# Attention probabilities: transposing them once before the high/low split, and building the stacked operand's low rows by on-chip DMA

A Trainium2 kernel in raw Bass, reviewed for correctness before it was run.

## The reference

~~~python
import numpy as np
import jax
import jax.numpy as jnp
def _softmax(x, axis=-1):
    return jax.nn.softmax(x, axis=axis)
def _gelu(x):
    return jax.nn.gelu(x, approximate=True)
def _silu(x):
    return jax.nn.silu(x)
def _sigmoid(x):
    return jax.nn.sigmoid(x)
def _layernorm(x, axis=-1, eps=1e-05):
    m = jnp.mean(x, axis=axis, keepdims=True)
    v = jnp.var(x, axis=axis, keepdims=True)
    return (x - m) / jnp.sqrt(v + eps)
def _scatter_add(tgt, idx, src, axis=0):
    return tgt.at[idx].add(src)
def _segment_sum(src, seg, n):
    return jax.ops.segment_sum(src, seg, n)
kernel_name = 'mk_xattn_ffn_d1_seqx_r2_4c7ecb'
def setup_inputs(seed: int=0):
    np.random.seed(seed)
    _w = jnp.asarray
    def _rec_inputs():
        import jax
        import jax.numpy as jnp
        _rk = jax.random.key(seed)
        x = 7.22e-05 + 1 * jax.random.normal(jax.random.fold_in(_rk, 1), (16, 512, 512), jnp.float32)
        _lenS = 512 - jax.random.randint(jax.random.fold_in(_rk, 7), (16,), 0, max(1, 512 // 4) + 1, jnp.int32)
        _lenS2 = 77 - jax.random.randint(jax.random.fold_in(_rk, 8), (16,), 0, max(1, 77 // 4) + 1, jnp.int32)
        _ctx_1024P = jax.random.normal(jax.random.fold_in(_rk, 11), (16, 16, 512), jnp.float32)
        _ctx_1024c = jax.random.dirichlet(jax.random.fold_in(_rk, 511), 0.3 * jnp.ones((16,), jnp.float32), (16, 77))
        _ctx_1024t = jnp.einsum('bsk,bkd->bsd', _ctx_1024c, _ctx_1024P)
        _ctx_1024t = _ctx_1024t * jax.lax.rsqrt(jnp.mean(jnp.square(_ctx_1024t)) + 1e-12) * 0.953939
        ctx_1024 = -0.000514642 + 1.00011 * (_ctx_1024t + 0.3 * jax.random.normal(jax.random.fold_in(_rk, 611), (16, 77, 512), jnp.float32))
        return (x, ctx_1024)
    x, ctx_1024 = _rec_inputs()
    def _L0_xattn_setup():
        import jax, jax.numpy as jnp
        import numpy as np
        B, L_ENC, L_DEC, D = (16, 256, 128, 512)
        key = jax.random.key(seed)
        k1, k2, k3, k4, k5, k6 = jax.random.split(key, 6)
        encoder_hc = jax.random.normal(k1, (B, L_ENC, D), dtype=jnp.float32)
        decoder_hq = jax.random.normal(k2, (B, L_DEC, D), dtype=jnp.float32)
        w_sim = jax.random.normal(k3, (3 * D,), dtype=jnp.float32) * 0.02
        b_sim = jax.random.normal(k4, (1,), dtype=jnp.float32) * 0.02
        W_qv = jax.random.normal(k5, (4 * D, D), dtype=jnp.float32) * 0.02
        b_qv = jax.random.normal(k6, (D,), dtype=jnp.float32) * 0.02
        return {'encoder_hc': encoder_hc, 'decoder_hq': decoder_hq, 'w_sim': w_sim, 'b_sim': b_sim, 'W_qv': W_qv, 'b_qv': b_qv}
    _L0_xattn_all = _L0_xattn_setup()
    _L0_xattn_in = {k: v for k, v in _L0_xattn_all.items() if k in ('w_sim', 'b_sim', 'W_qv', 'b_qv')}
    del _L0_xattn_all
    def _L0_ffn_setup():
        import jax, jax.numpy as jnp
        import numpy as np
        B, S, D_MODEL, D_FF = (4, 1024, 512, 2048)
        def _quantum_transform(hidden, theta, w_real, w_imag):
            imag = w_imag * jnp.sin(theta + hidden * 0.1)
            quantum_phase = jnp.cos(theta) * w_real + jnp.sin(theta) * w_imag
            return hidden + quantum_phase * imag * 0.1
        key = jax.random.key(seed)
        ks = jax.random.split(key, 8)
        return {'x': jax.random.normal(ks[0], (B, S, D_MODEL), dtype=jnp.float32), 'W1': jax.random.normal(ks[1], (D_MODEL, D_FF), dtype=jnp.float32) * (1.0 / np.sqrt(D_MODEL)), 'b1': jnp.zeros((D_FF,), dtype=jnp.float32), 'quantum_phases': jax.random.normal(ks[2], (D_FF,), dtype=jnp.float32) * (2.0 * np.pi), 'quantum_weights_real': jax.random.normal(ks[3], (D_FF,), dtype=jnp.float32) * 0.1, 'quantum_weights_imag': jax.random.normal(ks[4], (D_FF,), dtype=jnp.float32) * 0.1, 'W2': jax.random.normal(ks[5], (D_FF, D_MODEL), dtype=jnp.float32) * (1.0 / np.sqrt(D_FF)), 'b2': jnp.zeros((D_MODEL,), dtype=jnp.float32)}
    _L0_ffn_all = _L0_ffn_setup()
    _L0_ffn_in = {k: v for k, v in _L0_ffn_all.items() if k in ('W1', 'b1', 'quantum_phases', 'quantum_weights_real', 'quantum_weights_imag', 'W2', 'b2')}
    del _L0_ffn_all
    return {'x': x, 'ctx_1024': ctx_1024, 'L0_xattn_w_sim': _L0_xattn_in['w_sim'], 'L0_xattn_b_sim': _L0_xattn_in['b_sim'], 'L0_xattn_W_qv': _L0_xattn_in['W_qv'], 'L0_xattn_b_qv': _L0_xattn_in['b_qv'], 'L0_ffn_W1': _L0_ffn_in['W1'], 'L0_ffn_b1': _L0_ffn_in['b1'], 'L0_ffn_quantum_phases': _L0_ffn_in['quantum_phases'], 'L0_ffn_quantum_weights_real': _L0_ffn_in['quantum_weights_real'], 'L0_ffn_quantum_weights_imag': _L0_ffn_in['quantum_weights_imag'], 'L0_ffn_W2': _L0_ffn_in['W2'], 'L0_ffn_b2': _L0_ffn_in['b2']}
def reference(x, ctx_1024, L0_xattn_w_sim, L0_xattn_b_sim, L0_xattn_W_qv, L0_xattn_b_qv, L0_ffn_W1, L0_ffn_b1, L0_ffn_quantum_phases, L0_ffn_quantum_weights_real, L0_ffn_quantum_weights_imag, L0_ffn_W2, L0_ffn_b2):
    import jax
    import jax.numpy as jnp
    def _L0_xattn_ref(encoder_hc, decoder_hq, w_sim, b_sim, W_qv, b_qv):
        import jax, jax.numpy as jnp
        import numpy as np
        B, L_ENC, L_DEC, D = (16, 256, 128, 512)
        d = encoder_hc.shape[-1]
        w1, w2, w3 = (w_sim[:d], w_sim[d:2 * d], w_sim[2 * d:])
        Sim = (encoder_hc @ w1)[:, :, None] + (decoder_hq @ w2)[:, None, :] + jnp.einsum('bid,bjd->bij', encoder_hc * w3, decoder_hq) + b_sim[0]
        A = jax.nn.softmax(Sim, axis=2)
        hq_hat = jnp.einsum('bij,bjd->bid', A, decoder_hq)
        Batt = jax.nn.softmax(jnp.max(Sim, axis=2), axis=1)
        hc_bar = jnp.einsum('bi,bid->bd', Batt, encoder_hc)[:, None, :]
        hc_hat = jnp.broadcast_to(hc_bar, encoder_hc.shape)
        feats = jnp.concatenate([encoder_hc, hq_hat, encoder_hc * hq_hat, encoder_hc * hc_hat], axis=-1)
        hcq = feats @ W_qv + b_qv
        return hcq
    def _L0_ffn_ref(x, W1, b1, quantum_phases, quantum_weights_real, quantum_weights_imag, W2, b2):
        import jax, jax.numpy as jnp
        import numpy as np
        B, S, D_MODEL, D_FF = (4, 1024, 512, 2048)
        def _quantum_transform(hidden, theta, w_real, w_imag):
            imag = w_imag * jnp.sin(theta + hidden * 0.1)
            quantum_phase = jnp.cos(theta) * w_real + jnp.sin(theta) * w_imag
            return hidden + quantum_phase * imag * 0.1
        hidden = jnp.einsum('bsd,df->bsf', x, W1) + b1
        q = _quantum_transform(hidden, quantum_phases, quantum_weights_real, quantum_weights_imag)
        act = jax.nn.relu(q)
        return jnp.einsum('bsf,fd->bsd', act, W2) + b2
    x = x + _L0_xattn_ref(_layernorm(x, axis=-1), ctx_1024, L0_xattn_w_sim, L0_xattn_b_sim, L0_xattn_W_qv, L0_xattn_b_qv)
    x = x + _L0_ffn_ref(_layernorm(x, axis=-1), L0_ffn_W1, L0_ffn_b1, L0_ffn_quantum_phases, L0_ffn_quantum_weights_real, L0_ffn_quantum_weights_imag, L0_ffn_W2, L0_ffn_b2)
    return x
_drawn_inputs = setup_inputs
def setup_inputs(seed=0):
    import zlib
    import numpy as np
    out = dict(_drawn_inputs(seed))
    spreads = {'L0_ffn_b1': (0.0, 0.1), 'L0_ffn_b2': (0.0, 0.1)}
    factors = {'L0_xattn_b_qv': 3.124,
     'L0_ffn_quantum_phases': 8.0,
     'L0_ffn_quantum_weights_real': 41.652,
     'L0_ffn_quantum_weights_imag': 8.0}
    for name, (base, spread) in spreads.items():
        noise = np.random.default_rng([zlib.crc32(name.encode()), seed]).standard_normal(out[name].shape)
        drawn = base * np.exp(spread * noise) if base else spread * noise
        out[name] = jnp.asarray(drawn.astype(out[name].dtype))
    for name, factor in factors.items():
        out[name] = (out[name] * factor).astype(out[name].dtype)
    return out
~~~

## The kernel before

This version passed the check below.

Parts that the change does not touch are left out, as marked.

~~~python
from contextlib import ExitStack
import numpy as np
import concourse.bass as bass
from concourse import mybir
ALU = mybir.AluOpType
ACT = mybir.ActivationFunctionType
AX = mybir.AxisListType
F32 = mybir.dt.float32
F32R = mybir.dt.float32r
P = 128
TWO_PI = 2 * np.pi
TURN = 1 / TWO_PI
TWO_PI_BELOW = float(np.nextafter(np.float32(TWO_PI), np.float32(0)))
PI_BELOW = float(np.nextafter(np.float32(np.pi), np.float32(0)))
ROUND = 1.5 * 2.0 ** 23
TP1 = 6.28125
TP2 = float(np.float32(np.round((TWO_PI - TP1) * 2 ** 20) / 2 ** 20))
TP3 = float(np.float32(TWO_PI - TP1 - TP2))
EPS = 1e-5
def xattn_ffn(nc, x, ctx_rows, w_sim, b_sim, W_qv, b_qv, W1, b1, theta, w_real, w_imag, W2, b2, x_turned, out):
    B, R, D = x.shape
    J = ctx_rows.shape[1]
    F = W1.shape[1]
    C = D // P
    RT = R // P
    FT = F // P
    CR = 126
    CN = -(-B * J // CR)
    JA = P - J
    JB = 2 * J - JA
    GAP = 6
    TAIL = 64
    NV = 4 * FT + 2 * C
    LAG = 3
    NA = 10
    NW1 = 4
    NW2 = 5
    HSCALE = float(0.1 * TURN)
    assert R == 512 and D == 512 and C * CR <= R and CN == GAP + 4 and FT % 4 == 0 and B % 2 == 0
    assert TAIL <= J and 2 * J >= P and JB <= P
    x_rows = x.rearrange("b (t p) d -> b p t d", p=P)
    out_rows = out.rearrange("b (t p) d -> b p t d", p=P)
# ... lines 43 to 46 left out
    w1x_dram = nc.dram_tensor("w1x_dram", [FT, P, 2, C, P], F32).ap()
    w2x_dram = nc.dram_tensor("w2x_dram", [FT, P, 2, D], F32).ap()
    wqx_dram = nc.dram_tensor("wqx_dram", [C, P, 2, D], F32).ap()
    g_dram = nc.dram_tensor("g_dram", [CN, P, C, CR], F32).ap()
    stat_dram = nc.dram_tensor("stat_dram", [2, 3 * RT, P], F32).ap()
    hqw_dram = nc.dram_tensor("hqw_dram", [B * J, D], F32).ap()
    with ExitStack() as ctx:
        def sb(name, shape, dt=F32):
            return ctx.enter_context(nc.sbuf_tensor(name, shape, dt))
        def psum(name, shape):
            return ctx.enter_context(nc.psum_tensor(name, shape, F32))
        def sem(name):
            return ctx.enter_context(nc.semaphore(name))
        acc = psum("acc", [P, RT, D])
        hid = psum("hid", [P, 2, R])
        mis = psum("mis", [P, 2, 512])
        w1_raw = sb("w1_raw", [P, 2, C, P])
        w1s = sb("w1s", [P, NW1, 2, C, P], F32R)
# ... lines 65 to 68 left out
        T = sb("T", [P, 2, 2, C, R], F32R)
        X = sb("X", [P, 3, RT, D])
# ... lines 71 to 74 left out
        act = sb("act", [P, 4, 2, R], F32R)
        prs = sb("prs", [P, 2, 2, R], F32R)
        w0s = sb("w0s", [P, 2, 2, D], F32R)
        full = sb("full", [P, C, R])
        ctx_raw = sb("ctx_raw", [P, 4, D])
        hq_raw, hqw_raw, hq_tail, hqw_tail = (ctx_raw[:, c] for c in range(4))
        tmp_w = sb("tmp_w", [P, D])
        bqv_bc = sb("bqv_bc", [P, D])
        b2_bc = sb("b2_bc", [P, D])
        w2_bc = sb("w2_bc", [P, D])
        simt = tmp_w[0:J]
        g_raw = tmp_w[:, 0:C * J]
        prob = sb("prob", [P, RT, J])
        at_s = sb("at_s", [P, 2, R], F32R)
        assert 2 * J + JB == 4 * J - JA
        split_prob = prs[:].rearrange("p a b r -> p (a b r)")[:, 0:RT * (2 * J + JB)].rearrange(
            "p (t k) -> p t k", t=RT)
        split_high = [split_prob[:, :, 2 * k * J:(2 * k + 1) * J] for k in range(2)]
        e_bc = sb("e_bc", [P, R])
        mean_bc = sb("mean_bc", [P, R])
        hqs = sb("hqs", [P, 2, D], F32R)
        hqw = sb("hqw", [P, 2, D], F32R)
        gs = sb("gs", [P, 2, C * J], F32R)
        ident = sb("ident", [P, P])
        vj = sb("vj", [P, 1])
        vraw = sb("vraw", [P, 1])
        cols = sb("cols", [P, NV])
# ... lines 102 to 152 left out
        ctx_in = sem("ctx_in"); x1_in = sem("x1_in"); xt_in = sem("xt_in"); stat_st = sem("stat_st"); bc_in = sem("bc_in"); srow_t = sem("srow_t"); srow_done = sem("srow_done"); xs_done = sem("xs_done"); x_in = sem("x_in")
        ctx_hi = sem("ctx_hi"); g_hi = sem("g_hi"); g_lo = sem("g_lo"); hq_lo = sem("hq_lo")
        hq0_in = sem("hq0_in"); hqw0_in = sem("hqw0_in"); vraw_done = sem("vraw_done"); v_done = sem("v_done")
        st1 = sem("st1"); mo1 = sem("mo1"); rs1 = sem("rs1"); xn1 = sem("xn1"); tr1 = sem("tr1")
        t1_hi = sem("t1_hi"); t1_lo = sem("t1_lo"); sim_done = sem("sim_done"); simt_done = sem("simt_done")
        simr_done = sem("simr_done"); rmax_done = sem("rmax_done"); shift_done = sem("shift_done")
        exp_done = sem("exp_done"); rsum_done = sem("rsum_done"); rrec_done = sem("rrec_done")
        prob_done = sem("prob_done"); mbc_done = sem("mbc_done"); gmax_done = sem("gmax_done")
        ebc_done = sem("ebc_done"); erec_done = sem("erec_done"); at_done = sem("at_done")
        split_hi = sem("split_hi"); split_lo = sem("split_lo"); at_out = sem("at_out")
        hqh_done = sem("hqh_done"); full_done = sem("full_done")
        hbr_done = sem("hbr_done"); hb_done = sem("hb_done")
        w0t_done = sem("w0t_done"); w0_hi = sem("w0_hi"); w0_lo = sem("w0_lo")
        prt_done = sem("prt_done"); pr_hi = sem("pr_hi"); pr_lo = sem("pr_lo")
        chunk_done = sem("chunk_done"); att_done = sem("att_done")
        x2_done = sem("x2_done"); xb2_done = sem("xb2_done")
        st2 = sem("st2"); mo2 = sem("mo2"); rs2 = sem("rs2"); xn2 = sem("xn2"); tr2 = sem("tr2")
        t2_hi = sem("t2_hi"); t2_lo = sem("t2_lo")
        def need(eng, s, count):
# ... lines 172 to 174 left out
        FIRST = NA - LAG
        STREAM = FT + C
        assert STREAM % 5 == 0 and STREAM % 2 == 0 and C % 2 == 0
        SPLITS = {f + 1: [f] for f in range(FIRST)}
        SPLITS.update({NA - 2: [FIRST], NA - 1: [FIRST + 1], NA: [FIRST + 2, FIRST + 3, FIRST + 4],
                       NA + 1: [FIRST + 5, FIRST + 6], NA + 2: [FIRST + 7, FIRST + 8], NA + 3: [FIRST + 9, FIRST + 10],
                       NA + 4: [FIRST + 11], NA + 5: [FIRST + 12]})
        LAST_SPLITS = {f + 1: [f] for f in range(FT - 1)}
# ... lines 183 to 193 left out
        def eaten_at(p, last):
            if last or p < FIRST:
                return p + LAG
            if p < FIRST + C:
                return NA
            return max(p - C + LAG, NA + 2)
        def loads_at(f, last):
            q = [p for p in range(NW2, FT if last else STREAM) if eaten_at(p - NW2, last) + 1 == f]
            return [f + 1] * (f + 1 < NW2) + q
        assert STREAM % NW2 == 0 and FT % NW1 == 0
        assert [eaten_at(STREAM - NW2 + p, False) + 1 - FT for p in range(NW2)] == list(range(-1, NW2 - 1))
        def tile_source(p, last, w2, wq):
            if last or p < FIRST:
# ... lines 207 to 267 left out
        def _(sp):
# ... lines 269 to 295 left out
            def stack_load(n, raw, tail, src, done):
                rows = bass.ds(n * J, J)
                sp.dma_start(raw[0:J], src[rows, :]).then_inc(done, 16)
                sp.dma_start(raw[J:P], src[bass.ds(n * J, JA), :]).then_inc(done, 16)
                sp.dma_start(tail[TAIL:JB], src[bass.ds(n * J + JA - (J - TAIL), JB - TAIL), :]
                             ).then_inc(done, 16)
            def ctx_load(n):
# ... lines 303 to 308 left out
                    if k < GAP:
                        sp.wait_ge(p_stored[k % 4], 16 * (k // 4 + 1))
                    else:
                        sp.wait_ge(p_late[k - GAP], 16)
                g_view = g_raw.rearrange("p (c j) -> p c j", c=C)
                for k, off, size, at_j in g_parts(n):
                    sp.dma_start(g_view[:, :, at_j:at_j + size], g_dram[k, :, :, off:off + size]).then_inc(ctx_in, 16)
                stack_load(n, hq_raw, hq_tail, ctx_flat, ctx_in)
                stack_load(n, hqw_raw, hqw_tail, hqw_dram, ctx_in)
            def raw_tile_load(p):
                need(sp, w_lo, count_of(0, p) - 1)
                src = tile_source(p, False, w2_dram, [wqv_dram[2, :, c] for c in range(C)])
                sp.dma_start(w_raw[:, p % 2], src).then_inc(w_raw_in[p % 2], 16)
            def first_tile_load(c):
                need(sp, w_lo, c - 1)
                sp.dma_start(w_raw[:, c % 2], wqv_dram[2, :, c]).then_inc(w_raw_in[c % 2], 16)
            def raw_w1_load(f):
                need(sp, w1_lo, f - 1)
                sp.dma_start(w1_raw[:, f % 2], w1_dram[:, :, f * P:(f + 1) * P]).then_inc(w1_raw_in[f % 2], 16)
# ... lines 328 to 376 left out
            def body(b, par, first, last):
                n, pn = b + 1, 1 - par
                for f in range(FT):
# ... lines 380 to 382 left out
                        if 2 <= f < FT - 2:
                            raw_w1_load(f + 2)
                        for p in splits(f, last):
                            if p + 1 < STREAM:
                                raw_tile_load(p + 1)
                    if f == 4 and not first:
                        store(b - 1, pn)
                    if last:
                        continue
                    if n + 1 == B:
                        continue
                    if f == 6 and not first:
                        x_load(n + 1)
                    if f == NA - 2 and first:
                        for q in range(4):
                            sp.wait_ge(p_late[q], 16)
                        x_load(n + 1)
                    if f == NA + 1:
                        turned_load(n + 1)
# ... lines 402 to 410 left out
        def _(pe):
# ... lines 412 to 417 left out
            def stacked(dst, w, m, start, stop, done=None):
                pe.matmul(dst, w(P, 0), m(P, 0), start=start, stop=False)
                mm = pe.matmul(dst, w(JB, 1), m(JB, 1), start=False, stop=stop)
                if done is not None:
                    mm.then_inc(done, 1)
            def turn_vectors():
                pe.wait_ge(s_cols_in, 96)
                pe.transpose(hid[:, 1, 0:NV], tmp_w[0:NV, 0:P], ident[0:NV, 0:NV]).then_inc(s_cols, 1)
            def turn(k):
                m = chunk_rows(k)
                pe.wait_ge(c_raw[k % 4], 16 * (k // 4 + 1))
                need(pe, c_tlo, k - 3)
                for c in range(C):
                    tr = pe.transpose(acc[:, k % 4, c * CR:c * CR + m], c_rows[k % 4][0:m, c * P:(c + 1) * P],
                                      ident[0:m, 0:m])
                tr.then_inc(c_tr, 1)
            def multiply(k):
                m = chunk_rows(k)
# ... lines 436 to 472 left out
            def second(b, f, whole):
# ... lines 474 to 480 left out
                for t in range(RT):
# ... lines 482 to 490 left out
                    three(acc[:, t], a[:, 0], a[:, 1], w[:, 0], w[:, 1], begins, ends, done)
            def transpose_rows(n, t, rows, ready, done, left):
                pe.wait_ge(ready, RT * n + t + 1)
                need(pe, *left)
                for c in range(C):
                    tr = pe.transpose(mis[:, t % 2, c * P:(c + 1) * P], rows[:, c * P:(c + 1) * P], ident[:])
                tr.then_inc(done, 1)
            def tr_first(n, t):
                transpose_rows(n, t, x0n[:, t], xn1, tr1, (t2_lo, RT * n - 2 + t + 1) if t < 2 else (t1_lo, RT * n + t - 1))
            def turn_stats(n):
                pe.wait_ge(rs1, n + 1)
                pe.wait_ge(prt_done, C * n)
                pe.transpose(mis[0:3 * RT, 1, 0:P], row_x[:, 1:4].rearrange("p k t -> p (k t)"), ident[:]).then_inc(srow_t, 1)
            def tr_second(n, t):
                if t == 1 and n + 1 < B:
                    pe.wait_ge(srow_done, n + 1)
                transpose_rows(n, t, xin[:, t % 2], xn2, tr2, (prt_done, C * n + 3 + t) if t < 2 else (t2_lo, RT * n + t - 1))
            def sim(n, par):
                pe.wait_ge(g_lo, n + 1)
                pe.wait_ge(t1_lo, RT * (n + 1))
                for c in range(C):
                    g = gs[:, :, c * J:(c + 1) * J]
                    three(mis[0:J, 0], g[:, 0], g[:, 1], T[:, par, 0, c], T[:, par, 1, c],
                          c == 0, c == C - 1, sim_done if c == C - 1 else None)
            def sim_rows(n):
                pe.wait_ge(simt_done, n + 1)
                for t in range(RT):
                    tr = pe.transpose(mis[:, 1, t * J:(t + 1) * J], simt[:, t * P:(t + 1) * P], ident[0:J, 0:J])
                tr.then_inc(simr_done, 1)
            def spread_max(n):
                pe.wait_ge(rmax_done, n + 1)
                for t in range(RT):
                    tr = pe.transpose(mis[:, 0, t * P:(t + 1) * P], rmax[:, t:t + 1].to_broadcast([P, P]), ident[:])
                tr.then_inc(mbc_done, 1)
            def prob_turn(n):
                pe.wait_ge(split_lo, 2 * (n + 1))
                pe.wait_ge(ebc_done, n + 1)
                for t in range(RT):
                    rows = slice(t * P, (t + 1) * P)
                    pe.transpose(mis[:, 1, rows], split_prob[:, t, 0:P].bitcast(F32), ident[:])
                    tr = pe.transpose(mis[0:JB, 0, rows], split_prob[:, t, 2 * J:2 * J + JB].bitcast(F32), ident[:])
                tr.then_inc(at_done, 1)
            def hq_hat(n, c):
                if c == 0:
                    pe.wait_ge(at_out, 2 * (n + 1))
                    pe.wait_ge(hq_lo, 2 * (n + 1))
                if c >= 2:
                    pe.wait_ge(prt_done, C * n + c - 1)
                stacked(mis[:, c % 2], lambda k, a: hqs[0:k, a, c * P:(c + 1) * P], lambda k, a: at_s[0:k, a],
                        True, True, hqh_done)
            def products(n, par, first):
                hq_hat(n, 1)
                for t in range(RT):
                    if not first:
                        pe.wait_ge(a_evac, RT * (n - 1) + t + 1)
                    stacked(acc[:, t], lambda k, a: at_s[0:k, a, t * P:(t + 1) * P], lambda k, a: hqw[0:k, a],
                            True, False)
                for c in range(C):
# ... lines 549 to 560 left out
            def product_tile(n, c, t):
                if t == 0:
# ... lines 563 to 565 left out
                    else:
                        tile_ready(n - 1, FIRST + c)
                a = prs[:, c % 2, :, t * P:(t + 1) * P]
                w = ws[:, c if isinstance(n, int) and n == 0 else slot_of(FIRST + c)]
                three(acc[:, t], a[:, 0], a[:, 1], w[:, 0], w[:, 1], False, c == C - 1,
# ... lines 571 to 610 left out
            def body(b, par, first, last):
                n, pn = b + 1, 1 - par
                for f in range(FT):
                    if f != NA + 1 or last:
                        hidden(b, f, par)
                    if f == 4 and not last:
                        sim_rows(n)
                    if f == 5 and not last:
                        spread_max(n)
                    if f == 8 and not last:
                        prob_turn(n)
                    if f == 3 and not last:
                        sim(n, pn)
                    if f == NA and not last:
                        hidden(b, f + 1, par)
                        products(n, pn, False)
                        continue
                    if f == NA + 1 and not last:
                        continue
# ... lines 630 to 653 left out
        def _(sc):
            def turned_high(n, t, par, ready, done):
                sc.wait_ge(ready, RT * n + t + 1)
                nc.scalar.copy(T[:, par, 0, :, t * P:(t + 1) * P],
                               mis[:, t % 2].rearrange("p (c r) -> p c r", c=C)).then_inc(done, 1)
            def spread_high(n, c, par):
                sc.wait_ge(xs_done, 4 * n)
                nc.scalar.copy(T[:, par, 0, c], full[:, c]).then_inc(t1_hi, 1)
            def stat_rows(n):
                sc.wait_ge(srow_t, n)
                need(sc, xs_done, 4 * (n - 1))
                nc.scalar.copy(srow, mis[0:3 * RT, 1, 0:P]).then_inc(srow_done, 1)
            def full_copy(n, t):
                if t == 0:
                    need(sc, pr_lo, C * n)
                nc.scalar.copy(full[:, :, t * P:(t + 1) * P], mis[:, t % 2].rearrange("p (c r) -> p c r", c=C)
                               ).then_inc(full_done, 1)
            def w1q_high(c):
                sc.wait_ge(s_w1q_raw[c], 16)
                nc.scalar.copy(w1q[:, 0, c], w1q_raw[:, c]).then_inc(s_w1q_hi, 1)
            def high_parts(k):
                sc.wait_ge(c_tr, k + 1)
                need(sc, c_mm, k - 3)
                nc.scalar.copy(c_turned[k % 4][:, 0], acc[:, k % 4, 0:C * CR]).then_inc(c_thi, 1)
                sc.wait_ge(cols_done, 1)
                need(sc, g_stored[g_slot(k)], g_stores(g_slot(k), k))
                for c in range(C):
                    cs = slice(c * CR, (c + 1) * CR)
                    nc.scalar.activation(c_gfull[g_slot(k)][:, cs], acc[:, k % 4, cs], ACT.Identity,
                                         bias=w1c[:, c:c + 1], scale=w3c[:, c:c + 1]).then_inc(c_g, 1)
            def product_copy(k):
                m = chunk_rows(k)
                sc.wait_ge(c_mm, k + 1)
                sc.wait_ge(p_stored[k % 4], 16 * (k // 4))
                nc.scalar.copy(c_product[k % 4][0:m], hid[0:m, k % 2]).then_inc(c_copy, 1)
            def first_tile_high(c):
                sc.wait_ge(w_raw_in[c % 2], 16 * (c // 2 + 1))
                nc.scalar.copy(ws[:, c, 0], w_raw[:, c % 2]).then_inc(w_hi, 1)
            def g_high(n):
                if n == 0:
                    sc.wait_ge(c_g, C)
                else:
                    sc.wait_ge(ctx_in, ctx_count(n))
                    sc.wait_ge(att_done, RT * n)
                nc.scalar.copy(gs[:, 0].rearrange("p (c j) -> p c j", c=C), g_source(n)).then_inc(g_hi, 1)
            def context_high(n):
                for raw, tail, dst in ((hq_raw, hq_tail, hqs), (hqw_raw, hqw_tail, hqw)):
                    if n == 0:
                        sc.wait_ge(hq0_in if raw is hq_raw else hqw0_in, 48)
                    nc.scalar.copy(dst[:, 0], raw).then_inc(ctx_hi, 1)
                    nc.scalar.copy(dst[TAIL:JB, 1], tail[TAIL:JB]).then_inc(ctx_hi, 1)
            def tile_high(p):
                s = slot_of(p)
                sc.wait_ge(w_raw_in[p % 2], 16 * (C // 2 + p // 2 + 1))
                wait_left(sc, 0, p, False)
                need(sc, w_st[s], 16 * (p // NW2))
                nc.scalar.copy(ws[:, s, 0], w_raw[:, p % 2]).then_inc(w_hi, 1)
            def w1_high(f):
                s = f % NW1
                sc.wait_ge(w1_raw_in[f % 2], 16 * (f // 2 + 1))
                need(sc, hid_done, f - NW1 + 1)
                need(sc, w1_st[s], 16 * (f // NW1))
                nc.scalar.copy(w1s[:, s, 0], w1_raw[:, f % 2]).then_inc(w1_hi, 1)
            def phase_and_hidden(b, f):
                g = FT * b + f
# ... lines 719 to 732 left out
            def sim_bias(n):
                sc.wait_ge(sim_done, n + 1)
                sc.wait_ge(v_done, n + 1)
                nc.scalar.activation(simt[:], mis[0:J, 0], ACT.Identity, bias=vj[0:J], scale=1.0
                                     ).then_inc(simt_done, 1)
            def row_exponentials(n):
                sc.wait_ge(shift_done, n + 1)
                nc.scalar.activation(prob[:], prob[:], ACT.Exp).then_inc(exp_done, 1)
            def max_exponentials(n):
                sc.wait_ge(gmax_done, n + 1)
                nc.scalar.activation(e_bc[:], mis[:, 0], ACT.Exp, bias=gmax[:], scale=1.0, accum_out=esum[:]
                                     ).then_inc(ebc_done, 1)
            def prob_high(n):
                sc.wait_ge(prob_done, n + 1)
                nc.scalar.copy(split_high[0], prob[:]).then_inc(split_hi, 1)
                nc.scalar.copy(split_high[1], prob[:]).then_inc(split_hi, 1)
            def stack_out(n):
                sc.wait_ge(at_done, n + 1)
                need(sc, att_done, RT * n)
                nc.scalar.copy(at_s[:, 0], mis[:, 1]).then_inc(at_out, 1)
            def w0_high(n, c):
                sc.wait_ge(w0t_done, C * n + c + 1)
                nc.scalar.copy(w0s[:, c % 2, 0], tmp_w[:]).then_inc(w0_hi, 1)
            def pr_high(n, c):
                sc.wait_ge(prt_done, C * n + c + 1)
                nc.scalar.copy(prs[:, c % 2, 0], full[:, c]).then_inc(pr_hi, 1)
            def cols_load():
                col = lambda v: v.rearrange("(t p) -> t p", p=P)
                at = lambda k, n: tmp_w[k:k + n, 0:P]
# ... lines 762 to 765 left out
            def attention_first():
# ... lines 767 to 777 left out
                high_parts(2)
                for t in range(2, RT):
                    turned_high(0, t, 0, tr1, t1_hi)
                    full_copy(0, t)
                high_parts(3)
                sim_bias(0)
                high_parts(4)
                row_exponentials(0)
                max_exponentials(0)
                prob_high(0)
                high_parts(5)
                stack_out(0)
                context_high(0)
                high_parts(6)
                high_parts(7)
                high_parts(8)
                w0_high(0, 0)
                pr_high(0, 0)
                high_parts(9)
                first_tile_high(0)
                w0_high(0, 1)
                pr_high(0, 1)
                product_copy(6)
# ... lines 801 to 817 left out
            def body(b, par, first, last):
                n, pn = b + 1, 1 - par
                for f in range(FT):
                    g = FT * b + f
                    if f == 1 and not last:
                        spread_high(n, 0, pn)
                        spread_high(n, 1, pn)
                    if f == 5 and not last:
                        row_exponentials(n)
                    if f == 6 and not last:
                        prob_high(n)
                    if f == NA - 1 and not last:
                        stack_out(n)
                        w0_high(n, 0)
                    if f == NA and not last:
                        w0_high(n, 1)
                    phase_and_hidden(b, f)
                    if first and f < FT - 2:
                        w1_high(f + 2)
                    if f == NA + 1 and first:
                        for p in splits(f, last):
                            tile_high(p)
# ... lines 840 to 878 left out
        def _(ve):
            chain = [0]
            def link(ins):
                chain[0] += 1
                ins.then_inc(s_chain, 1)
                ve.wait_ge(s_chain, chain[0])
            def low(dst, value, high):
                return ve.tensor_tensor(dst, value, high.bitcast(F32), ALU.subtract)
            def stats_first(n, t):
# ... lines 888 to 896 left out
            def center(n, half):
                if half == 0:
                    ve.wait_ge(xt_in, 16 * n)
                    ve.wait_ge(bc_in, 32 * n)
                cs = slice(2 * half, 2 * half + 2)
                ve.tensor_tensor(full[:, cs], full[:, cs], mean_bc[:].unsqueeze(1).to_broadcast([P, 2, R]), ALU.subtract
                                 ).then_inc(xs_done, 1)
            def scale(n, half):
                ve.wait_ge(xs_done, 4 * n - 1 if half else 4 * n - 2)
                cs = slice(2 * half, 2 * half + 2)
                ve.tensor_tensor(full[:, cs], full[:, cs], e_bc[:].unsqueeze(1).to_broadcast([P, 2, R]), ALU.mult
                                 ).then_inc(xs_done, 1)
            def spread_low(n, c, par):
                ve.wait_ge(t1_hi, C * n + c + 1)
                low(T[:, par, 1, c], full[:, c], T[:, par, 0, c]).then_inc(t1_lo, 1)
            def norm_first(t):
                ve.wait_ge(rs1, 1)
                ve.tensor_scalar(x0n[:, t], X[:, 0, t], mv_x[:, t, 1:2], rstd_x[:, t:t + 1], ALU.subtract, ALU.mult
                                 ).then_inc(xn1, 1)
            def turned_low(n, t, par, high_done, done):
                ve.wait_ge(high_done, RT * n + t + 1)
                low(T[:, par, 1, :, t * P:(t + 1) * P], mis[:, t % 2].rearrange("p (c r) -> p c r", c=C),
                    T[:, par, 0, :, t * P:(t + 1) * P]).then_inc(done, 1)
            def phases():
# ... lines 921 to 946 left out
            def w1q_low(c):
                ve.wait_ge(s_w1q_hi, c + 1)
                low(w1q[:, 1, c], w1q_raw[:, c], w1q[:, 0, c]).then_inc(s_w1q_lo, 1)
            def low_part(k):
                ve.wait_ge(c_g, C * (k + 1))
                low(c_turned[k % 4][:, 1], acc[:, k % 4, 0:C * CR], c_turned[k % 4][:, 0]).then_inc(c_tlo, 1)
            def product_add(k):
                m = chunk_rows(k)
# ... lines 955 to 964 left out
            def first_tile_low(c):
                ve.wait_ge(w_hi, c + 1)
                low(ws[:, c, 1], w_raw[:, c % 2], ws[:, c, 0]).then_inc(w_lo, 1)
            def w1_low(f):
                ve.wait_ge(w1_hi, f + 1)
                low(w1s[:, f % NW1, 1], w1_raw[:, f % 2], w1s[:, f % NW1, 0]).then_inc(w1_lo, 1)
            def tile_low(p):
                ve.wait_ge(w_hi, count_of(0, p) + 1)
                low(ws[:, slot_of(p), 1], w_raw[:, p % 2], ws[:, slot_of(p), 0]).then_inc(w_lo, 1)
            def context_low(n):
                ve.wait_ge(ctx_hi, 4 * (n + 1))
                for raw, dst in ((hq_raw, hqs), (hqw_raw, hqw)):
                    low(dst[0:J, 1], raw[0:J], dst[0:J, 0]).then_inc(hq_lo, 1)
            def sim_column(n):
                if n == 0:
# ... lines 980 to 1000 left out
            def relu_low(g, f):
                ve.wait_ge(act_hi, g + 1)
                ve.scalar_tensor_tensor(out=act[:, f % 4, 1], in0=h2[:, f % 2], scalar=0.0,
                                        in1=act[:, f % 4, 0].bitcast(F32), op0=ALU.max, op1=ALU.subtract
                                        ).then_inc(act_lo, 1)
            def g_low(n):
                ve.wait_ge(g_hi, n + 1)
                parts = [gs[:, k].rearrange("p (c j) -> p c j", c=C) for k in range(2)]
                low(parts[1], g_source(n), parts[0]).then_inc(g_lo, 1)
            def row_max(n):
                ve.wait_ge(simr_done, n + 1)
                s = mis[:, 1, 0:RT * J].rearrange("p (t j) -> p t j", t=RT)
                ve.tensor_reduce(rmax[:], s, AX.X, ALU.max).then_inc(rmax_done, 1)
                ve.wait_ge(rmax_done, n + 1)
                ve.tensor_tensor(prob[:], s, rmax[:].unsqueeze(2).to_broadcast([P, RT, J]), ALU.subtract
                                 ).then_inc(shift_done, 1)
            def probabilities(n):
                ve.wait_ge(mbc_done, n + 1)
                ve.tensor_reduce(gmax[:], mis[:, 0], AX.X, ALU.max, negate=True).then_inc(gmax_done, 1)
                ve.wait_ge(exp_done, n + 1)
                ve.tensor_reduce(rsum[:], prob[:], AX.X, ALU.add).then_inc(rsum_done, 1)
                ve.wait_ge(rsum_done, n + 1)
                ve.reciprocal(rrec[:], rsum[:]).then_inc(rrec_done, 1)
                ve.wait_ge(rrec_done, n + 1)
                ve.tensor_tensor(prob[:], prob[:], rrec[:].unsqueeze(2).to_broadcast([P, RT, J]), ALU.mult
                                 ).then_inc(prob_done, 1)
            def row_mean_scale(n):
                ve.wait_ge(ebc_done, n + 1)
                ve.reciprocal(erec[:], esum[:]).then_inc(erec_done, 1)
            def prob_low(n):
                ve.wait_ge(split_hi, 2 * n + 2)
                low(split_prob[:, :, J:2 * J], prob[:], split_high[0]).then_inc(split_lo, 1)
                low(split_prob[:, :, 3 * J:2 * J + JB], prob[:, :, JA:J], split_high[0][:, :, JA:J]
                    ).then_inc(split_lo, 1)
            def second_stack_out(n):
                ve.wait_ge(at_done, n + 1)
                ve.tensor_copy(at_s[0:JB, 1], mis[0:JB, 0]).then_inc(at_out, 1)
            def row_mean(n, chunks=range(C)):
                for c in chunks:
                    if n == 0:
                        ve.wait_ge(full_done, RT)
                    else:
                        ve.wait_ge(xs_done, 4 * n)
                    need(ve, w0_lo if c == 0 else hbr_done, C * n + c)
                    ve.tensor_tensor_reduce(out=tmp_w[:], in0=full[:, c], in1=e_bc[:], scale=1.0, scalar=0.0,
                                            op0=ALU.mult, op1=ALU.add, accum_out=hb_raw[:, c:c + 1]
# ... lines 1047 to 1058 left out
            def w0_low(n, c):
                ve.wait_ge(w0_hi, C * n + c + 1)
                low(w0s[:, c % 2, 1], tmp_w[:], w0s[:, c % 2, 0]).then_inc(w0_lo, 1)
            def pr_chunk(n, c):
                ve.wait_ge(hqh_done, C * n + c + 1)
                ve.tensor_tensor(full[:, c], mis[:, c % 2], full[:, c], ALU.mult).then_inc(prt_done, 1)
            def chunk_low(n, c):
                ve.wait_ge(pr_hi, C * n + c + 1)
                low(prs[:, c % 2, 1], full[:, c], prs[:, c % 2, 0]).then_inc(pr_lo, 1)
            def chunk(n, c):
                if c >= 2:
# ... lines 1070 to 1108 left out
            def attention_first():
# ... lines 1110 to 1129 left out
                turned_low(0, 3, 0, full_done, t1_lo)
                product_add(1)
                sim_column(0)
                low_part(3)
                row_max(0)
                product_add(2)
                low_part(4)
                probabilities(0)
                row_mean_scale(0)
                prob_low(0)
                product_add(3)
                low_part(5)
                second_stack_out(0)
                row_mean(0)
                ve.wait_ge(s_w0, 16)
                ve.wait_ge(s_w3, 16)
                w0_chunk(0, 0)
                context_low(0)
                low_part(6)
                product_add(4)
                low_part(7)
                pr_chunk(0, 0)
# ... lines 1152 to 1181 left out
            def body(b, par, first, last):
                n, pn = b + 1, 1 - par
                for f in range(FT):
# ... lines 1185 to 1195 left out
                        norm_second(n, 0)
                        norm_second(n, 1)
                    if f == NA + 4 and not last:
                        norm_second(n, 2)
                        norm_second(n, 3)
                    reduce_phase(b, f)
                    if f > 0 or not first:
                        sine_term(g - 1, (f - 1) % FT)
                    if f == NA - 2 and not last:
                        second_stack_out(n)
                    if first and 3 <= f < 3 + CN - GAP:
                        product_add(GAP + f - 3)
                    if first and f < FT - 2:
                        w1_low(f + 2)
                    if f == 0 and not last:
                        scale(n, 0)
                        scale(n, 1)
                    if f == 1 and not last:
                        sim_column(n)
# ... lines 1215 to 1221 left out
                        add_b2(b, 1)
                    if f == 4:
                        add_b2(b, 2)
                        add_b2(b, 3)
                    if f == 4 and not last:
                        row_max(n)
                    if f == 5 and not last:
                        probabilities(n)
                    if f == 6 and not last:
                        prob_low(n)
                        row_mean_scale(n)
                        row_mean(n, range(0, C // 2))
                    if f == 7 and not last:
                        row_mean(n, range(C // 2, C))
                        context_low(n)
                    if f == NA - 2 and not last:
                        w0_chunk(n, 0)
                    if f == NA and not last:
                        pr_chunk(n, 1)
# ... lines 1241 to 1277 left out
        def _(po):
            po.memset(ident[:], 0.0).then_inc(s_ident0, 1)
            po.memset(mhalf[:], -0.5).then_inc(s_mhalf, 1)
            po.memset(eps_t[:], EPS).then_inc(s_mhalf, 1)
# ... lines 1282 to 1284 left out
            po.wait_ge(s_ident0, 1)
            po.affine_select(out=ident[:], in_=ident[:], compare_op=ALU.not_equal, fill=1.0, base=0,
                             pattern=[[-1, P]], channel_multiplier=1).then_inc(s_ident, 1)
            po.wait_ge(s_mhalf, 5)
# ... lines 1289 to 1383 left out
_INS = ['x', 'ctx_1024', 'L0_xattn_w_sim', 'L0_xattn_b_sim', 'L0_xattn_W_qv', 'L0_xattn_b_qv', 'L0_ffn_W1', 'L0_ffn_b1',
        'L0_ffn_quantum_phases', 'L0_ffn_quantum_weights_real', 'L0_ffn_quantum_weights_imag', 'L0_ffn_W2', 'L0_ffn_b2']
def kernel(**inputs):
# ... lines 1387 to 1392 left out
    for name in _INS:
        a = _np.ascontiguousarray(inputs[name])
        arrays[f"in_{name}"] = a
        args.append(nc.dram_tensor(f"in_{name}", a.shape, _mybir.dt.from_np(a.dtype), kind="ExternalInput").ap())
# ... lines 1397 to 1399 left out
    args.append(nc.dram_tensor("in_x_turned", a.shape, _mybir.dt.from_np(a.dtype), kind="ExternalInput").ap())
    shape = inputs['x'].shape
    args.append(nc.dram_tensor("out_x", shape, _mybir.dt.float32, kind="ExternalOutput").ap())
# ... lines 1403 to 1406 left out
~~~

## The change

The old code split the softmax probabilities into high and low parts first and transposed two stacked 128- and 103-row layouts. The new code transposes `prob` once into 77 rows of one PSUM bank. ACT writes the high part into both halves of `at_s`, DVE forms the low part in a free piece of `prs`, and two SBUF-to-SBUF DMAs place its rows under the high rows. This removes one ACT copy, one DVE subtraction and half of the PE transposes, and lets `prob_turn` and `stack_out` run one step earlier.

~~~diff
--- before.py
+++ after.py
@@ -85,12 +85,9 @@
         simt = tmp_w[0:J]
         g_raw = tmp_w[:, 0:C * J]
         prob = sb("prob", [P, RT, J])
         at_s = sb("at_s", [P, 2, R], F32R)
-        assert 2 * J + JB == 4 * J - JA
-        split_prob = prs[:].rearrange("p a b r -> p (a b r)")[:, 0:RT * (2 * J + JB)].rearrange(
-            "p (t k) -> p t k", t=RT)
-        split_high = [split_prob[:, :, 2 * k * J:(2 * k + 1) * J] for k in range(2)]
+        at_lo = prs[0:J, 1, 1]
         e_bc = sb("e_bc", [P, R])
         mean_bc = sb("mean_bc", [P, R])
         hqs = sb("hqs", [P, 2, D], F32R)
         hqw = sb("hqw", [P, 2, D], F32R)
@@ -158,9 +155,9 @@
         simr_done = sem("simr_done"); rmax_done = sem("rmax_done"); shift_done = sem("shift_done")
         exp_done = sem("exp_done"); rsum_done = sem("rsum_done"); rrec_done = sem("rrec_done")
         prob_done = sem("prob_done"); mbc_done = sem("mbc_done"); gmax_done = sem("gmax_done")
         ebc_done = sem("ebc_done"); erec_done = sem("erec_done"); at_done = sem("at_done")
-        split_hi = sem("split_hi"); split_lo = sem("split_lo"); at_out = sem("at_out")
+        at_out = sem("at_out"); at_low = sem("at_low"); at_in = sem("at_in"); at0_in = sem("at0_in")
         hqh_done = sem("hqh_done"); full_done = sem("full_done")
         hbr_done = sem("hbr_done"); hb_done = sem("hb_done")
         w0t_done = sem("w0t_done"); w0_hi = sem("w0_hi"); w0_lo = sem("w0_lo")
         prt_done = sem("prt_done"); pr_hi = sem("pr_hi"); pr_lo = sem("pr_lo")
@@ -314,8 +311,12 @@
                 for k, off, size, at_j in g_parts(n):
                     sp.dma_start(g_view[:, :, at_j:at_j + size], g_dram[k, :, :, off:off + size]).then_inc(ctx_in, 16)
                 stack_load(n, hq_raw, hq_tail, ctx_flat, ctx_in)
                 stack_load(n, hqw_raw, hqw_tail, hqw_dram, ctx_in)
+            def stack_low_in(n):
+                sp.wait_ge(at_low, n + 1)
+                sp.dma_start(at_s[J:P, 0].bitcast(F32), at_lo[0:JA].bitcast(F32)).then_inc(at_in, 16)
+                sp.dma_start(at_s[J:JB, 1].bitcast(F32), at_lo[JA:J].bitcast(F32)).then_inc(at_in, 16)
             def raw_tile_load(p):
                 need(sp, w_lo, count_of(0, p) - 1)
                 src = tile_source(p, False, w2_dram, [wqv_dram[2, :, c] for c in range(C)])
                 sp.dma_start(w_raw[:, p % 2], src).then_inc(w_raw_in[p % 2], 16)
@@ -388,8 +389,10 @@
                     if f == 4 and not first:
                         store(b - 1, pn)
                     if last:
                         continue
+                    if f == NA - 2:
+                        stack_low_in(n)
                     if n + 1 == B:
                         continue
                     if f == 6 and not first:
                         x_load(n + 1)
@@ -522,18 +525,17 @@
                 for t in range(RT):
                     tr = pe.transpose(mis[:, 0, t * P:(t + 1) * P], rmax[:, t:t + 1].to_broadcast([P, P]), ident[:])
                 tr.then_inc(mbc_done, 1)
             def prob_turn(n):
-                pe.wait_ge(split_lo, 2 * (n + 1))
-                pe.wait_ge(ebc_done, n + 1)
+                pe.wait_ge(prob_done, n + 1)
                 for t in range(RT):
-                    rows = slice(t * P, (t + 1) * P)
-                    pe.transpose(mis[:, 1, rows], split_prob[:, t, 0:P].bitcast(F32), ident[:])
-                    tr = pe.transpose(mis[0:JB, 0, rows], split_prob[:, t, 2 * J:2 * J + JB].bitcast(F32), ident[:])
+                    tr = pe.transpose(mis[0:J, 1, t * P:(t + 1) * P], prob[:, t], ident[:])
                 tr.then_inc(at_done, 1)
             def hq_hat(n, c):
                 if c == 0:
+                    pe.wait_ge(ebc_done, n + 1)
                     pe.wait_ge(at_out, 2 * (n + 1))
+                    pe.wait_ge(at_in if n else at0_in, 32 * max(n, 1))
                     pe.wait_ge(hq_lo, 2 * (n + 1))
                 if c >= 2:
                     pe.wait_ge(prt_done, C * n + c - 1)
                 stacked(mis[:, c % 2], lambda k, a: hqs[0:k, a, c * P:(c + 1) * P], lambda k, a: at_s[0:k, a],
@@ -616,9 +618,9 @@
                     if f == 4 and not last:
                         sim_rows(n)
                     if f == 5 and not last:
                         spread_max(n)
-                    if f == 8 and not last:
+                    if f == 7 and not last:
                         prob_turn(n)
                     if f == 3 and not last:
                         sim(n, pn)
                     if f == NA and not last:
@@ -741,16 +743,17 @@
             def max_exponentials(n):
                 sc.wait_ge(gmax_done, n + 1)
                 nc.scalar.activation(e_bc[:], mis[:, 0], ACT.Exp, bias=gmax[:], scale=1.0, accum_out=esum[:]
                                      ).then_inc(ebc_done, 1)
-            def prob_high(n):
-                sc.wait_ge(prob_done, n + 1)
-                nc.scalar.copy(split_high[0], prob[:]).then_inc(split_hi, 1)
-                nc.scalar.copy(split_high[1], prob[:]).then_inc(split_hi, 1)
             def stack_out(n):
                 sc.wait_ge(at_done, n + 1)
                 need(sc, att_done, RT * n)
-                nc.scalar.copy(at_s[:, 0], mis[:, 1]).then_inc(at_out, 1)
+                for k in range(2):
+                    nc.scalar.copy(at_s[0:J, k], mis[0:J, 1]).then_inc(at_out, 1)
+            def first_stack_low_in():
+                sc.wait_ge(at_low, 1)
+                nc.scalar.dma_start(at_s[J:P, 0].bitcast(F32), at_lo[0:JA].bitcast(F32)).then_inc(at0_in, 16)
+                nc.scalar.dma_start(at_s[J:JB, 1].bitcast(F32), at_lo[JA:J].bitcast(F32)).then_inc(at0_in, 16)
             def w0_high(n, c):
                 sc.wait_ge(w0t_done, C * n + c + 1)
                 nc.scalar.copy(w0s[:, c % 2, 0], tmp_w[:]).then_inc(w0_hi, 1)
             def pr_high(n, c):
@@ -783,12 +786,12 @@
                 sim_bias(0)
                 high_parts(4)
                 row_exponentials(0)
                 max_exponentials(0)
-                prob_high(0)
                 high_parts(5)
                 stack_out(0)
                 context_high(0)
+                first_stack_low_in()
                 high_parts(6)
                 high_parts(7)
                 high_parts(8)
                 w0_high(0, 0)
@@ -823,12 +826,11 @@
                         spread_high(n, 0, pn)
                         spread_high(n, 1, pn)
                     if f == 5 and not last:
                         row_exponentials(n)
-                    if f == 6 and not last:
-                        prob_high(n)
+                    if f == NA - 2 and not last:
+                        stack_out(n)
                     if f == NA - 1 and not last:
-                        stack_out(n)
                         w0_high(n, 0)
                     if f == NA and not last:
                         w0_high(n, 1)
                     phase_and_hidden(b, f)
@@ -1026,16 +1028,11 @@
                                  ).then_inc(prob_done, 1)
             def row_mean_scale(n):
                 ve.wait_ge(ebc_done, n + 1)
                 ve.reciprocal(erec[:], esum[:]).then_inc(erec_done, 1)
-            def prob_low(n):
-                ve.wait_ge(split_hi, 2 * n + 2)
-                low(split_prob[:, :, J:2 * J], prob[:], split_high[0]).then_inc(split_lo, 1)
-                low(split_prob[:, :, 3 * J:2 * J + JB], prob[:, :, JA:J], split_high[0][:, :, JA:J]
-                    ).then_inc(split_lo, 1)
-            def second_stack_out(n):
-                ve.wait_ge(at_done, n + 1)
-                ve.tensor_copy(at_s[0:JB, 1], mis[0:JB, 0]).then_inc(at_out, 1)
+            def stack_low(n):
+                ve.wait_ge(at_out, 2 * n + 1)
+                low(at_lo, mis[0:J, 1], at_s[0:J, 0]).then_inc(at_low, 1)
             def row_mean(n, chunks=range(C)):
                 for c in chunks:
                     if n == 0:
                         ve.wait_ge(full_done, RT)
@@ -1135,12 +1132,11 @@
                 product_add(2)
                 low_part(4)
                 probabilities(0)
                 row_mean_scale(0)
-                prob_low(0)
                 product_add(3)
                 low_part(5)
-                second_stack_out(0)
+                stack_low(0)
                 row_mean(0)
                 ve.wait_ge(s_w0, 16)
                 ve.wait_ge(s_w3, 16)
                 w0_chunk(0, 0)
@@ -1201,9 +1197,9 @@
                     reduce_phase(b, f)
                     if f > 0 or not first:
                         sine_term(g - 1, (f - 1) % FT)
                     if f == NA - 2 and not last:
-                        second_stack_out(n)
+                        stack_low(n)
                     if first and 3 <= f < 3 + CN - GAP:
                         product_add(GAP + f - 3)
                     if first and f < FT - 2:
                         w1_low(f + 2)
@@ -1227,9 +1223,8 @@
                         row_max(n)
                     if f == 5 and not last:
                         probabilities(n)
                     if f == 6 and not last:
-                        prob_low(n)
                         row_mean_scale(n)
                         row_mean(n, range(0, C // 2))
                     if f == 7 and not last:
                         row_mean(n, range(C // 2, C))
~~~

## The check

The check is the build for the chip, then a run in the instruction-level simulator with its race detector on. The run must end, and the outputs must be finite and agree with the reference within bounds. The ways it can end:

A. it passes
B. a data race: two accesses to the same memory (SBUF, PSUM or DRAM) that nothing orders, a PSUM bank conflict among them
C. a semaphore race: a wait that different increments can meet, or an increment or clear that is not ordered with a wait and can change what the wait sees
D. deadlock or hang: instructions wait on each other for ever, whether the build finds the cycle, the simulator stops, or the run times out
E. NaN or inf turns up in an output or on the way
F. wrong values: finite, but they differ from the reference by more than the check allows
G. a read of memory that was never written or still holds another tile's data, or an access out of bounds
H. the build refuses the kernel: no space, an operand or instruction that the hardware rules do not allow, or a check of the builder such as low-precision accumulation
I. the chip stops the program with an error

## The review, before the run

Sizes: J = 77, JA = 51, JB = 103, RT = C = 4, NA = 10.

**Layout: safe.** `at_s[J:P, 0]` is 51 rows and takes `at_lo[0:JA]`. `at_s[J:JB, 1]` is 26 rows and takes `at_lo[JA:J]`. This matches `hqs` and `hqw`, and `stacked` reads only 128 and 103 rows, all written. Both DMA sides are bitcast to F32, so no cast is asked for.

**`prob`: safe.** PE reads it after `prob_done`. The next writer, `row_max(n+1)`, waits for `simr_done`, which PE raises after `prob_turn(n)`.

**`at_lo` in `prs[0:J, 1, 1]`: safe.**
- The old readers are the product tiles of n-1. `stack_out` waits `att_done` at RT*n before raising `at_out`, and `stack_low` waits on `at_out`.
- The next writer is `chunk_low(n, 1)`. It follows `hqh_done`, and PE raises that only after waiting for the DMAs (`at_in` or `at0_in`).

**`mis[:, 0]`: safe.** `prob_turn` no longer writes it. `hq_hat(n, 0)` now waits `ebc_done`, so `max_exponentials` and the gmax reduction have finished.

**`mis[:, 1]` against PE: safe.** `row_max` ends before `prob_done`. `hq_hat(n, 1)` follows the waits on `at_out` 2(n+1) and on the DMA semaphore, and the DMA follows `at_low`. All three reads are therefore over before PE writes the bank again.

**Counts: safe.** `at_out` rises by two per sample, `at_low` by one. `at0_in` reaches 32 once, and `at_in` reaches 32n for n ≥ 1. `32 * max(n, 1)` needs a Python integer; the static chunk slices from `g_parts(n)` indicate unrolled samples.

**Deadlock: none found.**
- In the prologue, `low_part(5)` already needs `high_parts(5)`, which precedes `stack_out(0)` on ACT. ACT's later wait for `at_low` needs only `stack_low(0)`.
- In the body, SP blocks at f = 8 after that step's weight loads. DVE's `stack_low` at f = 8 needs ACT's f = 8 and PE's f = 7.

**`mis[0:J, 1]` between ACT and DVE: least trusted.** `stack_out` reads this bank twice, in `for k in range(2): nc.scalar.copy(at_s[0:J, k], mis[0:J, 1]).then_inc(at_out, 1)`. `stack_low` waits `at_out` at `2 * n + 1`, which is the first copy only. It then reads `mis[0:J, 1]` in `low(at_lo, mis[0:J, 1], at_s[0:J, 0])`. Nothing in that wait orders the DVE read against the second ACT copy.

In the body, `reduce_phase(b, 8)` precedes `stack_low` on DVE. It probably waits for `phase_and_hidden(b, 8)`, which follows both copies on ACT, so later samples are probably ordered by accident.

The prologue has no such cover. DVE runs `low_part(5)` and then `stack_low(0)`. `low_part(5)` waits on `c_g`, raised before `stack_out(0)`. By the timing on the Trainium skill's Vector engine and ScalarE pages, `low_part(5)` takes about 650 ns and each 512-column ACT copy about 570 ns. If `at_done` is already up, the second copy spans roughly 570 to 1100 ns and DVE enters near 650 ns. If `at_done` is late, both engines start together after the first copy.

The Trainium skill's PSUM page says two engines on one bank and quadrant collide even when both only read. The same columns and quadrants are involved here.

The older code never does this. `low_part` waits for all the `c_g` activations, though it needs only the high copy. The first sample's `turned_low` waits `full_done`, not `t1_hi`. Both put the DVE read after ACT's last read of the bank. Waiting for `2 * n + 2` would do the same here.

What stays open is whether the detector counts two reads as a bank conflict. If it looks only for pairs with a write, the version should pass.

**Numerics: safe.** The split is the same, taken after the transpose instead of before it.

Chances: A 0.41, B 0.47, C 0.02, D 0.04, E 0.01, F 0.01, G 0.01, H 0.02, I 0.01.

Forecast: B.

## The result

The version failed with a data race.

~~~text
PsumBankConflict: PSUM bank conflict (core 0): DVE READ(mis) and the earlier Activation READ(mis) both use PSUM bank 7, partitions 0-31, and nothing orders them: the earlier instruction is Activation instruction #55 and engine DVE is only synchronized with Activation instructions through #54. Two engines may not access one 2048-byte PSUM bank within the same 32-partition quadrant at the same time, reads included and whether or not their bytes overlap (here partitions 0-76 on Activation and 0-76 on DVE): the bank is one single-ported RAM per partition and the hardware does not arbitrate. On trn2 the NEFF runs to completion and NRT reports TRAINIUM_NC_ERROR_TYPE_PSUM_COLLISION (NRT_EXEC_COMPLETED_WITH_ERR, code 1004), a colliding read can return corrupted data and a colliding Activation or DVE write is mostly dropped; measured for every pairing of a PE write, an Activation read or write and a DVE read or write in one block, clean across quadrants and across banks. Order the two with a semaphore wait, or put them on different banks. (neuron-cc's scheduler fences such pairs, in a pass concourse does not run; Tile serializes the accesses to each PSUM bank.)
Prior Instruction I-11300 : ACT TensorCopy out=[dt.float32r@at_s_set+512:[[1024, 77], [1, 512]]] in=[dt.float32@mis_set+512:[[1024, 77], [1, 512]]]  update:S[at_out]++1
Current Instruction I-14978 : DVE TensorTensor wait:S[at_out]>=1 out=[dt.float32r@prs_set+1536:[[2048, 77], [1, 512]]] in=[dt.float32@mis_set+512:[[1024, 77], [1, 512]], dt.float32@at_s_set:[[1024, 77], [1, 512]]] op=AluOpType.subtract  update:S[at_low]++1
~~~

## The repair

A later version passed the same check. Against the failing version:

~~~diff
--- before.py
+++ after.py
@@ -741,20 +741,21 @@
                 sc.wait_ge(shift_done, n + 1)
                 nc.scalar.activation(prob[:], prob[:], ACT.Exp).then_inc(exp_done, 1)
             def max_exponentials(n):
                 sc.wait_ge(gmax_done, n + 1)
                 nc.scalar.activation(e_bc[:], mis[:, 0], ACT.Exp, bias=gmax[:], scale=1.0, accum_out=esum[:]
                                      ).then_inc(ebc_done, 1)
             def stack_out(n):
                 sc.wait_ge(at_done, n + 1)
                 need(sc, att_done, RT * n)
-                for k in range(2):
-                    nc.scalar.copy(at_s[0:J, k], mis[0:J, 1]).then_inc(at_out, 1)
+                nc.scalar.copy(at_s[0:J, 0], mis[0:J, 1]).then_inc(at_out, 1)
+                sc.wait_ge(at_out, 2 * n + 1)
+                nc.scalar.copy(at_s[0:J, 1], at_s[0:J, 0].bitcast(F32)).then_inc(at_out, 1)
             def first_stack_low_in():
                 sc.wait_ge(at_low, 1)
                 nc.scalar.dma_start(at_s[J:P, 0].bitcast(F32), at_lo[0:JA].bitcast(F32)).then_inc(at0_in, 16)
                 nc.scalar.dma_start(at_s[J:JB, 1].bitcast(F32), at_lo[JA:J].bitcast(F32)).then_inc(at0_in, 16)
             def w0_high(n, c):
                 sc.wait_ge(w0t_done, C * n + c + 1)
                 nc.scalar.copy(w0s[:, c % 2, 0], tmp_w[:]).then_inc(w0_hi, 1)
             def pr_high(n, c):
                 sc.wait_ge(prt_done, C * n + c + 1)
~~~

## Why

**The fault.** After the change, ACT and DVE both read PSUM bank `mis[0:J, 1]` while building the stacked operand. ACT reads it twice in `stack_out`: `for k in range(2):` then `nc.scalar.copy(at_s[0:J, k], mis[0:J, 1]).then_inc(at_out, 1)`. DVE reads it once in `stack_low`: `low(at_lo, mis[0:J, 1], at_s[0:J, 0]).then_inc(at_low, 1)`.

The only wait directly in front of the DVE read is `ve.wait_ge(at_out, 2 * n + 1)`. Each sample raises `at_out` by two, so 2n + 1 is reached by the first ACT copy. That covers the data DVE needs, the high part in `at_s[0:J, 0]`. It says nothing about the second copy, which may still be reading the bank.

**How the message comes about.** The DVE instruction is printed with `wait:S[at_out]>=1`, so n = 0 and this is the `stack_low(0)` of `attention_first`. The earlier ACT instruction writes `at_s_set+512`, which is `at_s[0:J, 1]`, the k = 1 copy. Both read `mis_set+512`, on partitions 0-76.

The message places that ACT copy at instruction #55 and says DVE is synchronized only through #54, which fits the k = 0 copy. DVE's previous step, `low_part(5)`, waits on `c_g`. ACT raises that in `high_parts(5)`, before `stack_out(0)`, so it gives no later ordering.

The version before did not have this pair. ACT copied `mis[:, 1]` and DVE copied `mis[0:JB, 0]`, which are two banks. Transposing `prob` once put both evacuations on one bank.

**The repair.** One function changes.
- The first copy still reads `mis[0:J, 1]` and raises `at_out`.
- The second becomes `nc.scalar.copy(at_s[0:J, 1], at_s[0:J, 0].bitcast(F32)).then_inc(at_out, 1)`, which reads SBUF. This line removes the fault. ACT now reads the bank once per sample in `stack_out`, and the unchanged wait at 2n + 1 orders DVE after that read.
- `sc.wait_ge(at_out, 2 * n + 1)` on ACT does not touch the bank. It is needed by the new form, because the second copy now reads what the first one wrote on the same engine.

ACT and DVE may now both read `at_s[0:J, 0]` at once, but that is SBUF, to which the PSUM bank rule does not apply. `hq_hat` still waits for `at_out` at 2(n + 1), so both high halves are in place before the matmul. The repair is a cure, since the second bank access is gone and no check is bypassed. The repaired version passed the whole check, values included.

Raising DVE's wait to `2 * n + 2` would also order the pair by the same counting, and would keep DVE waiting for the second copy (not run).

**Not settled.** The message reports only the n = 0 pair. Whether later samples were ordered by `reduce_phase` ahead of `stack_low` depends on lines left out. The repair covers them either way.

## On a chip

By the Trainium skill's PSUM page, yes if the two reads overlap in time: a ScalarE read and a VectorE read on one bank and quadrant raised the collision error in every measured run, and colliding readers mostly got wrong data. The tool message names the same error and says that a colliding read can return corrupted data; whether this kernel's timing would bring the two reads together was not run on a chip.

## The review in hindsight

The review forecast B and named the pair that the message reports. The step that decided it was counting: "`stack_low` waits `at_out` at `2 * n + 1`, which is the first copy only." It then looked for other cover and separated the cases. It left the body as probably ordered by `reduce_phase`, and showed that in the prologue `low_part(5)` rests on `c_g`, raised before `stack_out(0)`. The message's `wait:S[at_out]>=1` confirms the prologue sample.

It left open "whether the detector counts two reads as a bank conflict", and so kept 0.41 on A. The message settles that with "reads included".

It could have strengthened the case from the diff alone: the removed `second_stack_out` read `mis[0:JB, 0]` while ACT read `mis[:, 1]`, so the shared bank is new with this change.

## What to carry to other kernels

When a change makes two engines evacuate the same PSUM bank where they used separate ones, list every read of that bank on each engine and order the last of one before the first of the other. A wait that covers the data an engine needs may still be too early for the bank, because a read against a read in one bank and quadrant also conflicts. If a value is needed twice, read PSUM once and make the second copy from SBUF, with a wait on the first copy. Check the prologue separately, since waits that happen to order the steady loop may be absent there.
